# Spreading the construction of the late slot tables over the first turn of the routed expert loop, with separate semaphores for row and expert tables

A Trainium2 kernel in raw Bass, reviewed for correctness before it was run.

## The reference

~~~python
import numpy as np
import jax
import jax.numpy as jnp
def _softmax(x, axis=-1):
    return jax.nn.softmax(x, axis=axis)
def _gelu(x):
    return jax.nn.gelu(x, approximate=True)
def _silu(x):
    return jax.nn.silu(x)
def _sigmoid(x):
    return jax.nn.sigmoid(x)
def _layernorm(x, axis=-1, eps=1e-05):
    m = jnp.mean(x, axis=axis, keepdims=True)
    v = jnp.var(x, axis=axis, keepdims=True)
    return (x - m) / jnp.sqrt(v + eps)
def _scatter_add(tgt, idx, src, axis=0):
    return tgt.at[idx].add(src)
def _segment_sum(src, seg, n):
    return jax.ops.segment_sum(src, seg, n)
kernel_name = 'mk_sandwich_d1_jaxref_r8_1efdc5'
def setup_inputs(seed: int=0):
    np.random.seed(seed)
    _w = jnp.asarray
    def _L0_attn_setup():
        import jax, jax.numpy as jnp
        import numpy as np
        K_DIM = 64
        SQRT_K = float(np.sqrt(K_DIM))
        def build_metric(halves, diagonals_nk):
            H, K = diagonals_nk.shape
            iu, ju = np.triu_indices(K, k=1)
            m = jnp.zeros((H, K, K), dtype=halves.dtype).at[:, iu, ju].set(halves)
            m = m + m.transpose(0, 2, 1)
            d = np.arange(K)
            return m.at[:, d, d].set(diagonals_nk)
        key = jax.random.key(seed)
        ks = jax.random.split(key, 6)
        B, W, C, H = (2, 256, 128, 16)
        K = C // H
        return {'in_sequence_bwc': jax.random.normal(ks[0], (B, W, C), dtype=jnp.float32), 'projection_1nck': jax.random.normal(ks[1], (1, H, C, K), dtype=jnp.float32), 'halves': jax.random.normal(ks[2], (H, K * (K + 1) // 2 - K), dtype=jnp.float32), 'diagonals_nk': jax.random.normal(ks[3], (H, K), dtype=jnp.float32), 'mixer_w': jax.random.normal(ks[4], (C, C), dtype=jnp.float32), 'mixer_b': jax.random.normal(ks[5], (C,), dtype=jnp.float32)}
    _L0_attn_in = _L0_attn_setup()
    def _L0_ffn_setup():
        import jax, jax.numpy as jnp
        import numpy as np
        E = 8
        H = 128
        M = 256
        K = 2
        SE = 1
        BSZ, SEQ = (2, 128)
        W_SCALE = 0.02
        key = jax.random.key(seed)
        ks = jax.random.split(key, 9)
        return {'x': jax.random.normal(ks[0], (BSZ, SEQ, H), jnp.float32), 'gate_w': jax.random.normal(ks[1], (E, H), jnp.float32) * W_SCALE, 'beta': jnp.zeros((E,), jnp.float32), 'gate_proj_w': jax.random.normal(ks[2], (E, H, M), jnp.float32) * W_SCALE, 'up_proj_w': jax.random.normal(ks[3], (E, H, M), jnp.float32) * W_SCALE, 'down_proj_w': jax.random.normal(ks[4], (E, M, H), jnp.float32) * W_SCALE, 'shared_gate_w': jax.random.normal(ks[5], (SE, H, M), jnp.float32) * W_SCALE, 'shared_up_w': jax.random.normal(ks[6], (SE, H, M), jnp.float32) * W_SCALE, 'shared_down_w': jax.random.normal(ks[7], (SE, M, H), jnp.float32) * W_SCALE}
    _L0_ffn_in = _L0_ffn_setup()
    _d = {'L0_attn_in_sequence_bwc': _L0_attn_in['in_sequence_bwc'], 'L0_attn_projection_1nck': _L0_attn_in['projection_1nck'], 'L0_attn_halves': _L0_attn_in['halves'], 'L0_attn_diagonals_nk': _L0_attn_in['diagonals_nk'], 'L0_attn_mixer_w': _L0_attn_in['mixer_w'], 'L0_attn_mixer_b': _L0_attn_in['mixer_b'], 'L0_ffn_gate_w': _L0_ffn_in['gate_w'], 'L0_ffn_beta': _L0_ffn_in['beta'], 'L0_ffn_gate_proj_w': _L0_ffn_in['gate_proj_w'], 'L0_ffn_up_proj_w': _L0_ffn_in['up_proj_w'], 'L0_ffn_down_proj_w': _L0_ffn_in['down_proj_w'], 'L0_ffn_shared_gate_w': _L0_ffn_in['shared_gate_w'], 'L0_ffn_shared_up_w': _L0_ffn_in['shared_up_w'], 'L0_ffn_shared_down_w': _L0_ffn_in['shared_down_w']}
    _x0 = _d['L0_attn_in_sequence_bwc']
    _d['L0_attn_in_sequence_bwc'] = jax.random.normal(jax.random.fold_in(jax.random.key(seed), 1), (2, 2048, 128), dtype=_x0.dtype)
    del _x0
    return _d
def reference(L0_attn_in_sequence_bwc, L0_attn_projection_1nck, L0_attn_halves, L0_attn_diagonals_nk, L0_attn_mixer_w, L0_attn_mixer_b, L0_ffn_gate_w, L0_ffn_beta, L0_ffn_gate_proj_w, L0_ffn_up_proj_w, L0_ffn_down_proj_w, L0_ffn_shared_gate_w, L0_ffn_shared_up_w, L0_ffn_shared_down_w):
    def _L0_attn_ref(in_sequence_bwc, projection_1nck, halves, diagonals_nk, mixer_w, mixer_b):
        import jax, jax.numpy as jnp
        import numpy as np
        K_DIM = 64
        SQRT_K = float(np.sqrt(K_DIM))
        def build_metric(halves, diagonals_nk):
            H, K = diagonals_nk.shape
            iu, ju = np.triu_indices(K, k=1)
            m = jnp.zeros((H, K, K), dtype=halves.dtype).at[:, iu, ju].set(halves)
            m = m + m.transpose(0, 2, 1)
            d = np.arange(K)
            return m.at[:, d, d].set(diagonals_nk)
        B, W, C = in_sequence_bwc.shape
        metric_nkk = build_metric(halves, diagonals_nk)
        proj_nck = projection_1nck[0]
        proj_bnwk = jnp.einsum('bwc,nck->bnwk', in_sequence_bwc, proj_nck)
        pm_bnwk = jnp.einsum('bnwk,nkl->bnwl', proj_bnwk, metric_nkk)
        dots_bnww = jnp.einsum('bnwl,bnvl->bnwv', pm_bnwk, proj_bnwk)
        nudged_bnwk = jnp.einsum('bnwv,bnvk->bnwk', dots_bnww, proj_bnwk)
        nudged_bwc = nudged_bnwk.transpose(0, 2, 1, 3).reshape(B, W, C)
        return nudged_bwc @ mixer_w.T + mixer_b
    def _L0_ffn_ref(x, gate_w, beta, gate_proj_w, up_proj_w, down_proj_w, shared_gate_w, shared_up_w, shared_down_w):
        import jax, jax.numpy as jnp
        import numpy as np
        E = 8
        H = 128
        M = 256
        K = 2
        SE = 1
        BSZ, SEQ = (2, 128)
        W_SCALE = 0.02
        B0, S0, H0 = x.shape
        xt = x.reshape(-1, H0)
        B = xt.shape[0]
        logits = xt @ gate_w.T
        _, idx = jax.lax.top_k(logits + beta, K)
        probs = jax.nn.sigmoid(jnp.take_along_axis(logits, idx, axis=-1))
        c = jnp.zeros((B, E), xt.dtype).at[jnp.arange(B)[:, None], idx].add(probs)
        g = jnp.einsum('bh,ehm->bem', xt, gate_proj_w)
        u = jnp.einsum('bh,ehm->bem', xt, up_proj_w)
        h = jax.nn.silu(g) * u
        eo = jnp.einsum('bem,emh->beh', h, down_proj_w)
        combined = jnp.einsum('beh,be->bh', eo, c)
        sg = jnp.einsum('bh,ehm->bem', xt, shared_gate_w)
        su = jnp.einsum('bh,ehm->bem', xt, shared_up_w)
        sh = jax.nn.silu(sg) * su
        shared_out = jnp.einsum('bem,emh->beh', sh, shared_down_w).sum(axis=1)
        return (combined + shared_out).reshape(B0, S0, H0)
    x = L0_attn_in_sequence_bwc
    x = x + _layernorm(_L0_attn_ref(_layernorm(x, axis=-1), L0_attn_projection_1nck, L0_attn_halves, L0_attn_diagonals_nk, L0_attn_mixer_w, L0_attn_mixer_b), axis=-1)
    x = x + _layernorm(_L0_ffn_ref(_layernorm(x, axis=-1), L0_ffn_gate_w, L0_ffn_beta, L0_ffn_gate_proj_w, L0_ffn_up_proj_w, L0_ffn_down_proj_w, L0_ffn_shared_gate_w, L0_ffn_shared_up_w, L0_ffn_shared_down_w), axis=-1)
    return x
_drawn_inputs = setup_inputs
def setup_inputs(seed=0):
    import zlib
    import numpy as np
    out = dict(_drawn_inputs(seed))
    spreads = {'L0_ffn_beta': (0.0, 0.1)}
    factors = {}
    for name, (base, spread) in spreads.items():
        noise = np.random.default_rng([zlib.crc32(name.encode()), seed]).standard_normal(out[name].shape)
        drawn = base * np.exp(spread * noise) if base else spread * noise
        out[name] = jnp.asarray(drawn.astype(out[name].dtype))
    for name, factor in factors.items():
        out[name] = (out[name] * factor).astype(out[name].dtype)
    return out
~~~

## The kernel before

This version passed the check below.

Parts that the change does not touch are left out, as marked.

~~~python
from contextlib import ExitStack
import concourse.bass as bass
from concourse import mybir
F32 = mybir.dt.float32
F32R = mybir.dt.float32r
BF16 = mybir.dt.bfloat16
I32 = mybir.dt.int32
U32 = mybir.dt.uint32
ALU = mybir.AluOpType
ACT = mybir.ActivationFunctionType
AX = mybir.AxisListType
P = 128
G = 4
EPS = 1e-5
TOPK = 2
def build_sandwich(nc, x, proj, halves, diag, mixer_w, mixer_b, gate_w, beta,
                   wg, wu, wd, sg, su, sd, out):
    B, W, C = x.shape
    H, K = diag.shape
    E, _, M = wg.shape
    MC = M // P
    TPB = W // P
    QS = TPB // G
    STEPS = B * QS
    TILES = B * TPB
    T = B * W
    assert C == P and H * K == P and B == 2 and TOPK * M == 4 * P and STEPS == E
    REGION = T + P
    ROW = P + 4
    EMPTY_REGION = E * REGION
    UNROLL = 12
    SLOTS = (TOPK * T + E * (P - 1)) // P
    TURNS = -(-SLOTS // UNROLL)
    EARLY = 5
    LATE = TURNS * UNROLL - UNROLL
    assert (EARLY * G * P * TOPK - E * (P - 1)) // P >= UNROLL
    NOWHERE = TOPK * T
    SRC = 4
    SENT = 16 * G * TOPK
    x_v = x.rearrange("b (p j) c -> p b j c", p=P)
    out_v = out.rearrange("b (p j) c -> p b j c", p=P)
    with ExitStack() as ctx:
        def sb(name, shape, dt=F32):
            return ctx.enter_context(nc.sbuf_tensor(name, shape, dt))
        def sem(name):
            return ctx.enter_context(nc.semaphore(name))
        rows_d = nc.dram_tensor("expert_rows", [EMPTY_REGION + P, ROW], F32).ap()
        res_d = nc.dram_tensor("expert_results", [TOPK * T, C], F32).ap()
        res_v = res_d.rearrange("(k p t) c -> p k t c", k=TOPK, p=P)
        X = sb("X", [P, B, TPB, C])
        xnT = sb("xnT", [P, B, TPB * P])
        x1 = sb("x1", [P, B, TPB, C])
        DIRECT = STEPS - 2
# ... lines 54 to 80 left out
        WT = sb("WT", [P, P])
# ... lines 82 to 90 left out
        LT = sb("LT", [P, P])
# ... lines 92 to 160 left out
        bank = [ctx.enter_context(nc.psum_tensor(f"bank{i}", [P, 512], F32)) for i in range(8)]
# ... lines 162 to 225 left out
        choose_c = sem("choose_c")
        mask_done = sem("mask_done")
        th_done = sem("th_done")
        prob_c = sem("prob_c")
        prefix_mm = sem("prefix_mm")
        place_c = sem("place_c")
        src_x_done = sem("src_x_done")
        src_done = sem("src_done")
        rows_out = [sem(f"rows_out{u}") for u in range(SRC)]
        gu_mm = sem("gu_mm")
        silu_done = sem("silu_done")
        hid_done = sem("hid_done")
        ysh_mm = sem("ysh_mm")
        ysh_done = sem("ysh_done")
        down_c = sem("down_c")
        gu_hi_done = sem("gu_hi_done")
        gu_lo_done = sem("gu_lo_done")
        empty_out = sem("empty_out")
        pads_out = sem("pads_out")
        tab_c = sem("tab_c")
        pad_ready = sem("pad_ready")
        tables = sem("tables")
        early_c = sem("early_c")
        early_tables = sem("early_tables")
        row_in = [sem(f"row_in{v}") for v in range(UNROLL)]
        rowT_tr = sem("rowT_tr")
        rh_done = sem("rh_done")
        rl_done = sem("rl_done")
        slot_mm = sem("slot_mm")
        slot_silu = sem("slot_silu")
        slot_hid = sem("slot_hid")
        hidT_tr = sem("hidT_tr")
        hidT_done = sem("hidT_done")
        y_mm = sem("y_mm")
        eo_done = sem("eo_done")
        res_out = [sem(f"res_out{v}") for v in range(UNROLL)]
        y_in = [sem(f"y_in{n}") for n in range(STEPS)]
        z0_done = sem("z0_done")
        units = [(n, 0, G) for n in range(STEPS - 1)] + [(STEPS - 1, 0, G // 2), (STEPS - 1, G // 2, G // 2)]
        UNITS = len(units)
        z_mm = sem("z_mm")
        sumsq4_done = sem("sumsq4_done")
        ln4_c = sem("ln4_c")
# ... lines 269 to 272 left out
        def after(eng, s, value):
            if not isinstance(value, int) or value > 0:
                eng.wait_ge(s, value)
        def slots(body, lag, eng):
            for v in range(UNROLL):
                body(0, v)
            with eng.Fori(1, TURNS - 1) as j:
                for v in range(UNROLL):
                    body(j, v)
            for r in range((TURNS - 1) * UNROLL, SLOTS + lag):
                body(r // UNROLL, r % UNROLL)
        def uses(v):
# ... lines 285 to 289 left out
        def tile(t, s, i):
            return t[:, s // QS, s % QS * G + i, :]
        def bc(ap, axis, shape):
            return ap.unsqueeze(axis).to_broadcast(shape)
        @block.sync
        def _(sp):
# ... lines 296 to 302 left out
            sp.dma_start(gw[:], gate_w).then_inc(router_w_in, 16)
            sp.dma_start(beta_bc[:], bc(beta, 0, [P, E])).then_inc(router_w_in, 16)
            sp.dma_start(gu_f[:, E, 0:M], sg[0]).then_inc(shared_in, 16)
            sp.dma_start(gu_f[:, E, M:2 * M], su[0]).then_inc(shared_in, 16)
# ... lines 307 to 311 left out
            sp.wait_ge(route_consts, 1)
            sp.dma_start(rows_d[EMPTY_REGION:EMPTY_REGION + P, :], empty_row[:]).then_inc(empty_out, 16)
            first_row = [sp.alloc_register(f"first_row{v}") for v in range(UNROLL)]
            def load(j, v):
                after(sp, res_out[v], j * 16)
                row = sp.snap(first_row[v], min_val=0, max_val=EMPTY_REGION)
                sp.dma_start(rowt[v][:, :], rows_d[bass.ds(row, P), :]).then_inc(row_in[v], 16)
            def loads(j, n):
                sp.reg_load(first_row[0:n], row_i[0:1, bass.ds(j * UNROLL, n)])
                for v in range(n):
                    load(j, v)
            sp.wait_ge(early_tables, 1)
            for u in range(SRC):
                sp.wait_ge(rows_out[u], SENT * len(range(u, EARLY, SRC)))
            loads(0, UNROLL)
            pad_at = [sp.alloc_register(f"pad_at{e}") for e in range(E)]
            sp.wait_ge(pad_ready, 1)
            sp.reg_load(pad_at, pad_row[0:1, 0:E])
            for e in range(E):
                row = sp.snap(pad_at[e], min_val=0, max_val=EMPTY_REGION)
                sp.dma_start(rows_d[bass.ds(row, P), :], empty_row[:]).then_inc(pads_out, 16)
            sp.wait_ge(tables, 1)
            for u in range(SRC):
                sp.wait_ge(rows_out[u], SENT * STEPS // SRC)
            sp.wait_ge(empty_out, 16)
            sp.wait_ge(pads_out, 16 * E)
            with sp.Fori(1, TURNS - 1) as j:
                loads(j, UNROLL)
            loads(TURNS - 1, SLOTS - (TURNS - 1) * UNROLL)
            for v in range(UNROLL):
                sp.wait_ge(res_out[v], 16 * uses(v))
            for s in range(STEPS):
                sp.dma_start(tiles(first_y, s), res_v[:, 0, s * G:(s + 1) * G, :]).then_inc(y_in[s], 16)
            for n, (s, at, count) in enumerate(units):
                sp.wait_ge(sum_done, n + 1)
                sp.dma_start(tiles(out_v, s)[:, at:at + count], tiles(first_y, s)[:, at:at + count]).then_inc(out_sent, 16)
            sp.wait_ge(out_sent, 16 * UNITS)
        @block.gpsimd
        def _(gp):
            done = [0]
            def link(ins):
                done[0] += 1
                ins.then_inc(pool_chain, 1)
                gp.wait_ge(pool_chain, done[0])
            nc.gpsimd.memset(mhalf[:], -0.5)
# ... lines 357 to 360 left out
            nc.gpsimd.memset(ones_row[:], 1.0)
            nc.gpsimd.tensor_scalar(lower[:], ident[0:2, 0:1], 1.0, None, ALU.subtract)
            nc.gpsimd.tensor_scalar(centre[:], ident[:], 1.0 / P, None, ALU.subtract).then_inc(consts, 1)
            link(nc.gpsimd.memset(headmask[:], 1.0))
            link(nc.gpsimd.affine_select(out=headmask[:], in_=headmask[:], compare_op=ALU.is_ge, fill=0.0,
                                         base=0, pattern=[[-K, H], [0, K]], channel_multiplier=1))
            link(nc.gpsimd.affine_select(out=headmask[:], in_=headmask[:], compare_op=ALU.is_ge, fill=0.0,
                                         base=K - 1, pattern=[[K, H], [0, K]], channel_multiplier=-1))
            nc.gpsimd.memset(mask[:], 0.0)
            nc.gpsimd.iota(iota8[:], pattern=[[1, E]], base=0, channel_multiplier=0,
                           allow_small_or_imprecise_dtypes=True)
            nc.gpsimd.iota(regbase[:], pattern=[[REGION, E]], base=0, channel_multiplier=0,
                           allow_small_or_imprecise_dtypes=True)
            nc.gpsimd.iota(carry[:], pattern=[[REGION, E]], base=0, channel_multiplier=0,
                           allow_small_or_imprecise_dtypes=True)
            nc.gpsimd.memset(upto_e[:], 0.0)
            nc.gpsimd.memset(taken[:], 0.0)
            nc.gpsimd.iota(iota_r[:], pattern=[[P, LATE]], base=0, channel_multiplier=0,
                           allow_small_or_imprecise_dtypes=True)
            nc.gpsimd.iota(ids[:], pattern=[[T, TOPK], [TPB, B], [1, TPB]], base=0, channel_multiplier=TILES)
            for u in range(SRC):
                nc.gpsimd.memset(src[u][:, :, :, P:ROW], 0.0)
            def ln1(s):
                gp.wait_ge(mv1_done, s + 1)
                nc.gpsimd.tensor_scalar(nmean1[:, s, :], mv1[:, s, :, 0], -1.0, None, ALU.mult)
                gp.wait_ge(vpe1_done, s + 1)
                link(nc.gpsimd.tensor_tensor(rstd1[:, s, :], vpe1[:, s, :], mhalf[:, 0, :], ALU.pow))
                nc.gpsimd.tensor_tensor(shift1[:, s, :], nmean1[:, s, :], rstd1[:, s, :],
                                        ALU.mult).then_inc(ln1_done, 1)
            for s in range(QS):
                ln1(s)
            gp.wait_ge(metric_in, 16 * K)
            nc.gpsimd.tensor_tensor(ubig[:].rearrange("p (h k) -> p h k", h=H),
                                    bc(ucomp[:], 1, [P, H, K]), headmask[:], ALU.mult).then_inc(metric_ready, 1)
            link(nc.gpsimd.tensor_scalar(iddiag[:], ident[:], dcomp[:], None, ALU.mult))
            gp.wait_ge(metric_ready, 1)
            nc.gpsimd.tensor_tensor(udiag[:], ubig[:], iddiag[:], ALU.add).then_inc(metric_ready, 1)
# ... lines 398 to 400 left out
            link(nc.gpsimd.affine_select(out=below[:], in_=below[:], compare_op=ALU.is_gt, fill=0.0,
                                         base=0, pattern=[[1, P]], channel_multiplier=-1))
            link(nc.gpsimd.memset(upto[:], 1.0))
            link(nc.gpsimd.affine_select(out=upto[:], in_=upto[:], compare_op=ALU.is_ge, fill=0.0,
                                         base=0, pattern=[[1, E], [-1, E]], channel_multiplier=0))
# ... lines 406 to 408 left out
            def powers(i, lo=0, hi=2):
# ... lines 410 to 417 left out
                if lo == 0:
                    ins.then_inc(rstd3_done, 1)
                else:
                    ins.then_inc(rstd2_done, 1)
            def scatter(i):
                for n in range(G * TOPK):
                    nc.gpsimd.indirect_dma_start(
                        rows_d, bass.IndirectOffsetOnAxis(ap=slot[i % SRC][:, n // TOPK, n % TOPK:n % TOPK + 1], axis=0),
                        src[i % SRC][:, n % TOPK, n // TOPK, :], None).then_inc(rows_out[i % SRC], 16)
            powers(-1, lo=1)
            ln1(QS + 2)
# ... lines 429 to 608 left out
        def _(dve):
            def stats1(s):
# ... lines 611 to 617 left out
                dve.wait_ge(mv1_done, s + 1)
                nc.vector.tensor_scalar(vpe1[:, s, :], mv1[:, s, :, 1], EPS, None, ALU.add).then_inc(vpe1_done, 1)
            def xnT_copy(s):
                dve.wait_ge(gram_tr, s + 1)
                nc.vector.tensor_copy(xnT[:, s // QS, s % QS * G * P:(s % QS + 1) * G * P],
                                      xnT_ps[s % 2][:, :]).then_inc(xnT_done, 1)
            def head_blocks(b):
                dve.wait_ge(chain_mm[b], 2)
                nc.vector.tensor_tensor(Gm[b][:], chain_ps[b], headmask[:].rearrange("p h k -> p (h k)"),
                                        ALU.mult).then_inc(chain_sb[b], 1)
            nc.vector.memset(warm[:], 0.0).then_inc(warm_set, 1)
            for n in range(QS):
# ... lines 630 to 641 left out
            nc.vector.scalar_tensor_tensor(out=bias_2[:], in0=bias_hi[:].bitcast(F32), scalar=lower[:], in1=bias_ps,
                                           op0=ALU.mult, op1=ALU.add).then_inc(bias_ready, 1)
            head_blocks(0)
            stats1(5)
# ... lines 646 to 658 left out
            def residual(i):
# ... lines 660 to 673 left out
                after(dve, rstd3_done, i - 1)
                nc.vector.tensor_scalar(vpe[i % 2][:, 0, :], mv3[i % 2][:, :, 1], EPS, None, ALU.add).then_inc(vpe3_done, 1)
            def normalise(i):
                dve.wait_ge(rstd3_done, i + 1)
                after(dve, rows_out[i % SRC], i // SRC * SENT)
                for n in range(G):
                    nc.vector.tensor_scalar(src[i % SRC][:, 0, n, 0:P], tile(x1, i, n), mv3[i % 2][:, n, 0:1],
                                            rstd[i % 2][:, 0, n:n + 1], ALU.subtract, ALU.mult).then_inc(xt_done, 1)
            def choose(i):
                CH = 3
                def link(ins, n):
                    ins.then_inc(choose_c, 1)
                    dve.wait_ge(choose_c, i * CH + n)
                dve.wait_ge(logits_mm, i + 1)
                nc.vector.tensor_tensor(lgb[:], lg_ps, bc(beta_bc[:], 1, [P, G, E]), ALU.add).then_inc(lgb_done, 1)
                dve.wait_ge(lgb_done, i + 1)
                for n in range(G):
# ... lines 691 to 695 left out
                link(nc.vector.tensor_tensor(chosen[:], iota8[:].unsqueeze(1).unsqueeze(1).to_broadcast([P, G, TOPK, E]),
                                             bc(ix[:, :, 0:TOPK], 3, [P, G, TOPK, E]), ALU.is_equal), 3)
                after(dve, prefix_mm, i)
                nc.vector.tensor_tensor(mask[:, 0:G, :], chosen[:, :, 0, :], chosen[:, :, 1, :],
                                        ALU.add).then_inc(mask_done, 1)
                dve.wait_ge(th_done, i + 1)
                nc.vector.tensor_tensor(picked[:], chosen[:], bc(th[i % 2][:], 2, [P, G, TOPK, E]),
                                        ALU.mult).then_inc(prob_c, 1)
                dve.wait_ge(prob_c, i * 2 + 1)
                nc.vector.tensor_reduce(weight[:], picked[:], axis=AX.X, op=ALU.add).then_inc(prob_c, 1)
            def places(i):
                u = i % SRC
                dve.wait_ge(prefix_mm, i + 1)
                nc.vector.tensor_tensor(place[:], pre_ps[:, 0:G, :], bc(carry[:], 1, [P, G, E]),
                                        ALU.add).then_inc(place_c, 1)
                dve.wait_ge(prob_c, i * 2 + 2)
                nc.vector.tensor_scalar(src[u][:, :, :, P + 1:P + 2].rearrange("p k i a -> p k (i a)"),
                                        weight[:].rearrange("p i k -> p k i"), 0.5, 0.5, ALU.mult, ALU.add)
                dve.wait_ge(place_c, i * 3 + 1)
                nc.vector.tensor_tensor(picked[:], chosen[:], bc(place[:], 2, [P, G, TOPK, E]),
                                        ALU.mult).then_inc(place_c, 1)
                nc.vector.tensor_copy(src[u][:, :, :, P:P + 1].rearrange("p k i a -> p k (i a)").bitcast(I32),
                                      ids[:, :, i // QS, i % QS * G:(i % QS + 1) * G])
                dve.wait_ge(place_c, i * 3 + 2)
                with nc.allow_low_precision(reason="whole numbers below 2 ** 24"):
                    nc.vector.tensor_reduce(slot[u][:], picked[:], axis=AX.X, op=ALU.add).then_inc(src_done, 1)
                nc.vector.tensor_tensor(carry[:], carry[:], pre_ps[:, G, :], ALU.add).then_inc(place_c, 1)
                dve.wait_ge(place_c, i * 3 + 3)
            def hidden(i, a):
                dve.wait_ge(silu_done, i * MC + a + 1)
                nc.vector.tensor_tensor(hT[i][a], silT[a][:], up_ps[a][:, :], ALU.mult).then_inc(hid_done, 1)
            def low(e):
                dve.wait_ge(gu_hi_done, e + 1)
                nc.vector.tensor_tensor(gu_lo[:, e, :], gu_f[:, e, :], gu_hi[:, e, :].bitcast(F32),
                                        ALU.subtract).then_inc(gu_lo_done, 1)
            def early_counts():
                nc.vector.tensor_tensor(cnti[0][:], carry[0:1, :], regbase[0:1, :], ALU.subtract).then_inc(early_c, 1)
            def early_ends():
                n = [1]
                def link(ins):
                    n[0] += 1
                    ins.then_inc(early_c, 1)
                    dve.wait_ge(early_c, n[0])
                dve.wait_ge(early_c, 1)
                link(nc.vector.tensor_scalar(nrows_i[0][:], cnti[0][:], 7, 7, ALU.logical_shift_right,
                                             ALU.logical_shift_left))
                link(nc.vector.tensor_copy(nrows[0][:], nrows_i[0][:]))
                nc.vector.tensor_scalar(step_of[0][:], nrows[0][:], -1.0, float(REGION), ALU.mult, ALU.add)
                link(nc.vector.tensor_tensor(ends8[0][:], upto[:], bc(nrows[0][:], 1, [1, E, E]), ALU.mult))
                nc.vector.tensor_reduce(ends[0][:], ends8[0][:], axis=AX.X, op=ALU.add).then_inc(early_c, 1)
            def early_rows():
                n = [5]
                def link(ins):
                    n[0] += 1
                    ins.then_inc(early_c, 1)
                    dve.wait_ge(early_c, n[0])
                dve.wait_ge(early_c, 5)
                nc.vector.tensor_scalar(upto_e[:, 1:E + 1], ends[0][:], float(UNROLL * P), None, ALU.min)
                link(nc.vector.tensor_tensor(early_past[:], bc(iota_r[:, 0:UNROLL], 2, [1, UNROLL, E]),
                                             bc(ends[0][:], 1, [1, UNROLL, E]), ALU.is_ge))
                nc.vector.tensor_tensor(taken[:, 0:E], upto_e[:, 1:E + 1], upto_e[:, 0:E], ALU.subtract)
                link(nc.vector.tensor_tensor(early_past_s[:], early_past[:], bc(step_of[0][:], 1, [1, UNROLL, E]),
                                             ALU.mult))
                link(nc.vector.tensor_reduce(early_row[:], early_past_s[:], axis=AX.X, op=ALU.add))
                with nc.allow_low_precision(reason="whole numbers below 2 ** 24"):
                    nc.vector.tensor_reduce(exp_i[:, 0:UNROLL], early_past[:], axis=AX.X, op=ALU.add)
                nc.vector.tensor_tensor(row_i[:, 0:UNROLL], early_row[:], iota_r[:, 0:UNROLL],
                                        ALU.add).then_inc(early_tables, 1)
            def make_tables():
                n = [0]
                def link(ins):
                    n[0] += 1
                    ins.then_inc(tab_c, 1)
                    dve.wait_ge(tab_c, n[0])
                nc.vector.tensor_copy(pad_row[:], carry[0:1, :]).then_inc(pad_ready, 1)
                link(nc.vector.scalar_tensor_tensor(out=cnti[1][:], in0=carry[0:1, :], scalar=float(P - 1),
                                                    in1=regbase[0:1, :], op0=ALU.add, op1=ALU.subtract))
                link(nc.vector.tensor_scalar(nrows_i[1][:], cnti[1][:], 7, 7, ALU.logical_shift_right,
                                             ALU.logical_shift_left))
                link(nc.vector.tensor_copy(nrows[1][:], nrows_i[1][:]))
                nc.vector.tensor_scalar(step_of[1][:], nrows[1][:], -1.0, float(REGION), ALU.mult, ALU.add)
                link(nc.vector.tensor_tensor(left[:], nrows[1][:], taken[:, 0:E], ALU.subtract))
                nc.vector.tensor_tensor(step_of[2][:], step_of[1][:], taken[:, 1:E + 1], ALU.add)
                link(nc.vector.tensor_tensor(ends8[1][:], upto[:], bc(left[:], 1, [1, E, E]), ALU.mult))
                link(nc.vector.tensor_reduce(ends[1][:], ends8[1][:], axis=AX.X, op=ALU.add))
                link(nc.vector.tensor_tensor(past, bc(iota_r[:], 2, [1, LATE, E]), bc(ends[1][:], 1, [1, LATE, E]),
                                             ALU.is_ge))
                nc.vector.tensor_tensor(past_s, past, bc(step_of[2][:], 1, [1, LATE, E]), ALU.mult)
                link(nc.vector.tensor_reduce(exp_f[:], past, axis=AX.X, op=ALU.add))
                nc.vector.tensor_scalar(exp_i[:, UNROLL:], exp_f[:], float(E - 1), None, ALU.min)
                link(nc.vector.tensor_reduce(row_f[:], past_s, axis=AX.X, op=ALU.add))
                link(nc.vector.scalar_tensor_tensor(out=row_g[:], in0=row_f[:], scalar=taken[:, 0:1], in1=iota_r[:],
                                                    op0=ALU.add, op1=ALU.add))
                nc.vector.tensor_scalar(row_i[:, UNROLL:], row_g[:], float(EMPTY_REGION), None,
                                        ALU.min).then_inc(tables, 1)
            variance2(0)
            residual(0)
            variance2(1)
            xnT_copy(4)
            normalise(0)
            residual(1)
            variance2(2)
            dve.wait_ge(router_w_in, 32)
            dve.wait_ge(route_consts, 1)
            choose(0)
            xnT_copy(5)
            places(0)
            for i in range(1, STEPS):
                normalise(i)
                if i + 1 < STEPS:
                    residual(i + 1)
                if i >= 2:
                    hidden(i - 2, 0)
                if i + 2 < STEPS:
                    variance2(i + 2)
                if i == 1:
                    xnT_copy(6)
                low(i - 1)
                choose(i)
                if i == 1:
                    xnT_copy(7)
                else:
                    hidden(i - 2, 1)
                places(i)
                if i == 1:
                    head_blocks(1)
                if i == EARLY - 1:
                    early_counts()
                if i == EARLY:
                    early_ends()
                if i == EARLY + 1:
                    early_rows()
            for a in range(MC):
                hidden(STEPS - 2, a)
            make_tables()
            low(STEPS - 1)
            for a in range(MC):
                hidden(STEPS - 1, a)
            def row_low(j, v):
                dve.wait_ge(rh_done, j * UNROLL + v + 1)
                nc.vector.tensor_tensor(rl[v % 4][:], rowT_ps[v % 2][:, 0:P], rh[v % 4][:].bitcast(F32),
                                        ALU.subtract).then_inc(rl_done, 1)
            def routed(j, v):
                r = j * UNROLL + v
                if not isinstance(r, int) or r < SLOTS:
                    dve.wait_ge(slot_silu, r + 1)
                    after(dve, hidT_tr, r - 1)
                    nc.vector.tensor_tensor(hid[v % 2], sgate[v % 2], gu_ps[v % 2][:, M:2 * M],
                                            ALU.mult).then_inc(slot_hid, 1)
                if not isinstance(r, int) or r + 2 < SLOTS:
                    row_low(*unit_at(j, v + 2))
                if not isinstance(r, int) or r >= 2:
                    w = (v - 2) % UNROLL
                    dve.wait_ge(y_mm, r - 1)
                    nc.vector.tensor_scalar(eo[w][:], y_ps[w % 2], rowt[w][:, P + 1:P + 2], None,
                                            ALU.mult).then_inc(eo_done, 1)
            row_low(0, 0)
            row_low(0, 1)
            slots(routed, 2, dve)
            for n in range(UNITS + 3):
                if n < STEPS and n % 2 == 0:
                    dve.wait_ge(y_in[n], 16 * TOPK)
                    nc.vector.tensor_tensor(tiles(first_y, n), tiles(first_y, n), tiles(second_y, n),
                                            ALU.add).then_inc(z0_done, 1)
                if n >= 3:
                    m = n - 3
                    s, at, count = units[m]
                    dve.wait_ge(ln4_c, m * 2 + 2)
                    for i in range(count):
                        last = nc.vector.scalar_tensor_tensor(
                            out=tile(first_y, s, at + i), in0=z_ps[m][:, i * P:(i + 1) * P],
                            scalar=rstd[m % 2][:, 1, i:i + 1], in1=tile(x1, s, at + i), op0=ALU.mult, op1=ALU.add)
                    last.then_inc(sum_done, 1)
        @block.tensor
        def _(pe):
            mm = nc.tensor.matmul
            Wf = Wc[:].rearrange("p h k -> p (h k)")
            def warm_up(n):
# ... lines 874 to 883 left out
            def gram(s):
                b = s // QS
                for i in range(G):
                    pe.wait_ge(xn_done, s * G + i + 1)
                    last = mm(S_ps[b], xn[s % 4][:, i, :], xn[s % 4][:, i, :], start=s % QS == 0 and i == 0,
                              stop=i == G - 1, skip_group_check=True)
                    if s % QS == QS - 1 and i == G - 1:
                        last.then_inc(gram_done, 1)
                    if i == 0:
                        after(pe, xnT_done, s - 1)
                    last = nc.tensor.transpose(xnT_ps[s % 2][:, i * P:(i + 1) * P], xn[s % 4][:, i, :], ident[:])
                last.then_inc(gram_tr, 1)
            def link(b, n, left, right):
                pe.wait_ge(chain_sb[b], n)
                mm(chain_ps[b], left, right, start=True, stop=True).then_inc(chain_mm[b], 1)
            def metric_T():
                pe.wait_ge(metric_ready, 1)
# ... lines 901 to 905 left out
            def attention(i):
# ... lines 907 to 912 left out
                if i >= 2:
                    pe.wait_ge(x1_done, (i - 1) * G)
                mm(attn_ps[i][:, :], ones_r[:], bc(bias_2[:], 1, [2, G, C]), start=True, stop=False,
                   skip_group_check=True)
                for n in range(G):
# ... lines 918 to 956 left out
            def prefix(i):
# ... lines 958 to 960 left out
                for n in range(G):
                    last = mm(pre_ps[:, n + 1:G + 1, :], ones_b[:], bc(mask[:, n, :], 1, [P, G - n, E]),
                              start=False, stop=n == G - 1)
                last.then_inc(prefix_mm, 1)
            def shared(i, a, part):
                if i == 0 and a == 0 and part == 0:
                    pe.wait_ge(shared_in, 48)
                    pe.wait_ge(xnT_done, STEPS)
                if i == 0 and a == 1:
                    for b in range(B):
                        pe.wait_ge(chain_sb[b], 5)
# ... lines 972 to 978 left out
                if part == 1:
                    last.then_inc(gu_mm, 1)
            def shared_down(i):
                if i == 0:
                    pe.wait_ge(down_c, 2)
                pe.wait_ge(hid_done, (i + 1) * MC)
                pe.wait_ge(xT_sb, min(i + 4, STEPS))
                after(pe, ysh_done, i)
                for a in range(MC):
# ... lines 988 to 994 left out
            gram(6)
            gram(7)
            for i in range(1, STEPS):
                if i + 2 < STEPS:
                    attention(i + 2)
                rows_T(i)
                if i >= 2:
                    shared(i - 1, 0, 0)
                logits(i)
                if i >= 3:
                    shared_down(i - 3)
                prefix(i)
                if i == 1:
                    link(1, 1, S_sb[1][:], Wf)
                    link(1, 2, Wf, T1[1][:])
                    link(1, 3, Gm[1][:], mixT[:])
                    link(1, 4, LT[:], R_sb[1][:])
                    shared(0, 0, 0)
                shared(i - 1, 0, 1)
                shared(i - 1, 1, 0)
                shared(i - 1, 1, 1)
            shared_down(STEPS - 3)
            for a in range(MC):
                shared(STEPS - 1, a, 0)
                shared(STEPS - 1, a, 1)
            pe.wait_ge(ysh_done, DIRECT)
            pe.wait_ge(x1_done, STEPS * G)
            pe.wait_ge(hid_done, STEPS * MC)
            pe.wait_ge(place_c, STEPS * 3)
            pe.wait_ge(early_tables, 1)
            pe.wait_ge(gu_lo_done, E)
            pe.wait_ge(down_c, 2 * (E + 1))
            def row_T(j, v):
                pe.wait_ge(row_in[v], j * 16 + 16)
                after(pe, rl_done, j * UNROLL + v - 1)
                nc.tensor.transpose(rowT_ps[v % 2][:, 0:P], rowt[v][:, 0:P], ident[:]).then_inc(rowT_tr, 1)
            own = [pe.alloc_register(f"expert{k}") for k in range(UNROLL + 2)]
            coming = [pe.alloc_register(f"next_expert{k}") for k in range(UNROLL)]
            def expert(v):
                return bass.ds(pe.snap(own[v + 2], min_val=0, max_val=E - 1), 1)
            def block_turns(j):
                for k in range(2):
                    pe.reg_mov(own[k], own[UNROLL + k])
                for k in range(UNROLL):
                    pe.reg_mov(own[k + 2], coming[k])
            def routed(j, v):
                r = j * UNROLL + v
                u = v % 2
                if not isinstance(r, int) or r < SLOTS:
                    e = expert(v)
                    hi, lo = rh[v % 4][:], rl[v % 4][:]
                    pe.wait_ge(rl_done, r + 1)
                    after(pe, slot_hid, r - 1)
                    mm(gu_ps[u][:, :], hi, gu_hi[:, e, :], start=True, stop=False)
                    mm(gu_ps[u][:, :], hi, gu_lo[:, e, :], start=False, stop=False)
                    mm(gu_ps[u][:, :], lo, gu_hi[:, e, :], start=False, stop=True).then_inc(slot_mm, 1)
                if not isinstance(r, int) or r + 2 < SLOTS:
                    row_T(*unit_at(j, v + 2))
                if v == 4 and (not isinstance(j, int) or j + 1 < TURNS):
                    if isinstance(j, int) and j == 0:
                        pe.wait_ge(tables, 1)
                    pe.reg_load(coming, exp_i[0:1, bass.ds((j + 1) * UNROLL, UNROLL)])
                if not isinstance(r, int) or 1 <= r <= SLOTS:
                    w = (v - 1) % 2
                    pe.wait_ge(slot_hid, r)
                    after(pe, hidT_done, r - 2)
                    for a in range(MC):
                        last = nc.tensor.transpose(hidT_ps[w][:, a * P:(a + 1) * P], hid[w][:, a * P:(a + 1) * P],
                                                   ident[:])
                    last.then_inc(hidT_tr, 1)
                if not isinstance(r, int) or r >= 2:
                    e = expert(v - 2)
                    after(pe, eo_done, r - 3)
                    pe.wait_ge(hidT_done, r - 1)
                    for a in range(MC):
                        last = mm(y_ps[u], hidT[u][:, a, :], down[:, e, a, :], start=a == 0, stop=a == MC - 1)
                    last.then_inc(y_mm, 1)
            def block_of(j, n):
                block_turns(j)
                for v in range(n):
                    routed(j, v)
            row_T(0, 0)
            row_T(0, 1)
            for k in range(2):
                pe.reg_mov(own[UNROLL + k], 0)
            pe.reg_load(coming, exp_i[0:1, 0:UNROLL])
            block_of(0, UNROLL)
            with pe.Fori(1, TURNS - 1) as j:
                block_of(j, UNROLL)
            block_of(TURNS - 1, SLOTS - (TURNS - 1) * UNROLL + 2)
            pe.wait_ge(slot_hid, SLOTS)
            pe.wait_ge(hidT_done, SLOTS)
# ... lines 1087 to 1092 left out
            def add_shared(n):
                s, at, count = units[n]
                for i in range(at, at + count):
                    part = z_ps[n][:, (i - at) * P:(i - at + 1) * P]
                    if s < DIRECT:
                        mm(part, yshT[:, s, i * P:(i + 1) * P], ident[:], start=i == at, stop=False,
                           skip_group_check=True)
                        continue
                    for a in range(MC):
                        mm(part, hT[s][a][:, i * P:(i + 1) * P], down[:, E, a, :], start=i == at and a == 0,
                           stop=False, skip_group_check=True)
            for n in range(DIRECT):
                add_shared(n)
            for n, (s, at, count) in enumerate(units):
# ... lines 1107 to 1115 left out
                if n in (1, 3):
                    add_shared(DIRECT + n // 2)
_INS = ["L0_attn_in_sequence_bwc", "L0_attn_projection_1nck", "L0_attn_halves", "L0_attn_diagonals_nk",
        "L0_attn_mixer_w", "L0_attn_mixer_b", "L0_ffn_gate_w", "L0_ffn_beta", "L0_ffn_gate_proj_w",
        "L0_ffn_up_proj_w", "L0_ffn_down_proj_w", "L0_ffn_shared_gate_w", "L0_ffn_shared_up_w",
        "L0_ffn_shared_down_w"]
def kernel(**inputs):
# ... lines 1123 to 1127 left out
    for name in _INS:
        a = np.ascontiguousarray(inputs[name])
        arrays[f"in_{name}"] = a
        args.append(nc.dram_tensor(f"in_{name}", a.shape, mybir.dt.from_np(a.dtype), kind="ExternalInput").ap())
    shape = inputs[_INS[0]].shape
    args.append(nc.dram_tensor("out_0", shape, F32, kind="ExternalOutput").ap())
# ... lines 1134 to 1137 left out
~~~

## The change

The late slot tables (first row and expert number for slots 12 and up) used to be built in one serial chain on the Vector engine before the routed loop began. The change keeps only `last_counts` ahead of the loop and cuts the rest into twelve `table_part` steps. These run at the ends of the first turn's slots, where the Vector engine would otherwise wait on other engines. The `tables` semaphore is split so that the row loads can start at `row_table`, while the Tensor engine picks up its next expert numbers later, at `v == 8`, on `expert_table`. The last `shared_down` also moves behind the final `shared` matmuls.

~~~diff
--- before.py
+++ after.py
@@ -243,9 +243,10 @@
         empty_out = sem("empty_out")
         pads_out = sem("pads_out")
         tab_c = sem("tab_c")
         pad_ready = sem("pad_ready")
-        tables = sem("tables")
+        row_table = sem("row_table")
+        expert_table = sem("expert_table")
         early_c = sem("early_c")
         early_tables = sem("early_tables")
         row_in = [sem(f"row_in{v}") for v in range(UNROLL)]
         rowT_tr = sem("rowT_tr")
@@ -329,9 +330,9 @@
             sp.reg_load(pad_at, pad_row[0:1, 0:E])
             for e in range(E):
                 row = sp.snap(pad_at[e], min_val=0, max_val=EMPTY_REGION)
                 sp.dma_start(rows_d[bass.ds(row, P), :], empty_row[:]).then_inc(pads_out, 16)
-            sp.wait_ge(tables, 1)
+            sp.wait_ge(row_table, 1)
             for u in range(SRC):
                 sp.wait_ge(rows_out[u], SENT * STEPS // SRC)
             sp.wait_ge(empty_out, 16)
             sp.wait_ge(pads_out, 16 * E)
@@ -760,35 +761,48 @@
                 with nc.allow_low_precision(reason="whole numbers below 2 ** 24"):
                     nc.vector.tensor_reduce(exp_i[:, 0:UNROLL], early_past[:], axis=AX.X, op=ALU.add)
                 nc.vector.tensor_tensor(row_i[:, 0:UNROLL], early_row[:], iota_r[:, 0:UNROLL],
                                         ALU.add).then_inc(early_tables, 1)
-            def make_tables():
-                n = [0]
-                def link(ins):
-                    n[0] += 1
-                    ins.then_inc(tab_c, 1)
-                    dve.wait_ge(tab_c, n[0])
+            def last_counts():
                 nc.vector.tensor_copy(pad_row[:], carry[0:1, :]).then_inc(pad_ready, 1)
-                link(nc.vector.scalar_tensor_tensor(out=cnti[1][:], in0=carry[0:1, :], scalar=float(P - 1),
-                                                    in1=regbase[0:1, :], op0=ALU.add, op1=ALU.subtract))
-                link(nc.vector.tensor_scalar(nrows_i[1][:], cnti[1][:], 7, 7, ALU.logical_shift_right,
-                                             ALU.logical_shift_left))
-                link(nc.vector.tensor_copy(nrows[1][:], nrows_i[1][:]))
-                nc.vector.tensor_scalar(step_of[1][:], nrows[1][:], -1.0, float(REGION), ALU.mult, ALU.add)
-                link(nc.vector.tensor_tensor(left[:], nrows[1][:], taken[:, 0:E], ALU.subtract))
-                nc.vector.tensor_tensor(step_of[2][:], step_of[1][:], taken[:, 1:E + 1], ALU.add)
-                link(nc.vector.tensor_tensor(ends8[1][:], upto[:], bc(left[:], 1, [1, E, E]), ALU.mult))
-                link(nc.vector.tensor_reduce(ends[1][:], ends8[1][:], axis=AX.X, op=ALU.add))
-                link(nc.vector.tensor_tensor(past, bc(iota_r[:], 2, [1, LATE, E]), bc(ends[1][:], 1, [1, LATE, E]),
-                                             ALU.is_ge))
-                nc.vector.tensor_tensor(past_s, past, bc(step_of[2][:], 1, [1, LATE, E]), ALU.mult)
-                link(nc.vector.tensor_reduce(exp_f[:], past, axis=AX.X, op=ALU.add))
-                nc.vector.tensor_scalar(exp_i[:, UNROLL:], exp_f[:], float(E - 1), None, ALU.min)
-                link(nc.vector.tensor_reduce(row_f[:], past_s, axis=AX.X, op=ALU.add))
-                link(nc.vector.scalar_tensor_tensor(out=row_g[:], in0=row_f[:], scalar=taken[:, 0:1], in1=iota_r[:],
-                                                    op0=ALU.add, op1=ALU.add))
-                nc.vector.tensor_scalar(row_i[:, UNROLL:], row_g[:], float(EMPTY_REGION), None,
-                                        ALU.min).then_inc(tables, 1)
+                nc.vector.scalar_tensor_tensor(out=cnti[1][:], in0=carry[0:1, :], scalar=float(P - 1),
+                                               in1=regbase[0:1, :], op0=ALU.add, op1=ALU.subtract).then_inc(tab_c, 1)
+            def table_part(n):
+                if n <= 9:
+                    dve.wait_ge(tab_c, n + 1)
+                if n == 0:
+                    nc.vector.tensor_scalar(nrows_i[1][:], cnti[1][:], 7, 7, ALU.logical_shift_right,
+                                            ALU.logical_shift_left).then_inc(tab_c, 1)
+                elif n == 1:
+                    nc.vector.tensor_copy(nrows[1][:], nrows_i[1][:]).then_inc(tab_c, 1)
+                elif n == 2:
+                    nc.vector.tensor_scalar(step_of[1][:], nrows[1][:], -1.0, float(REGION), ALU.mult, ALU.add)
+                    nc.vector.tensor_tensor(left[:], nrows[1][:], taken[:, 0:E], ALU.subtract).then_inc(tab_c, 1)
+                elif n == 3:
+                    nc.vector.tensor_tensor(ends8[1][:], upto[:], bc(left[:], 1, [1, E, E]), ALU.mult).then_inc(tab_c, 1)
+                elif n == 4:
+                    nc.vector.tensor_tensor(step_of[2][:], step_of[1][:], taken[:, 1:E + 1], ALU.add)
+                    nc.vector.tensor_reduce(ends[1][:], ends8[1][:], axis=AX.X, op=ALU.add).then_inc(tab_c, 1)
+                elif n == 5:
+                    nc.vector.tensor_tensor(past, bc(iota_r[:], 2, [1, LATE, E]), bc(ends[1][:], 1, [1, LATE, E]),
+                                            ALU.is_ge).then_inc(tab_c, 1)
+                elif n == 6:
+                    nc.vector.tensor_tensor(past_s, past, bc(step_of[2][:], 1, [1, LATE, E]),
+                                            ALU.mult).then_inc(tab_c, 1)
+                elif n == 7:
+                    nc.vector.tensor_reduce(row_f[:], past_s, axis=AX.X, op=ALU.add).then_inc(tab_c, 1)
+                elif n == 8:
+                    nc.vector.scalar_tensor_tensor(out=row_g[:], in0=row_f[:], scalar=taken[:, 0:1], in1=iota_r[:],
+                                                   op0=ALU.add, op1=ALU.add).then_inc(tab_c, 1)
+                elif n == 9:
+                    nc.vector.tensor_scalar(row_i[:, UNROLL:], row_g[:], float(EMPTY_REGION), None,
+                                            ALU.min).then_inc(row_table, 1)
+                elif n == 10:
+                    nc.vector.tensor_reduce(exp_f[:], past, axis=AX.X, op=ALU.add).then_inc(tab_c, 1)
+                elif n == 11:
+                    dve.wait_ge(tab_c, 11)
+                    nc.vector.tensor_scalar(exp_i[:, UNROLL:], exp_f[:], float(E - 1), None,
+                                            ALU.min).then_inc(expert_table, 1)
             variance2(0)
             residual(0)
             variance2(1)
             xnT_copy(4)
@@ -826,9 +840,9 @@
                 if i == EARLY + 1:
                     early_rows()
             for a in range(MC):
                 hidden(STEPS - 2, a)
-            make_tables()
+            last_counts()
             low(STEPS - 1)
             for a in range(MC):
                 hidden(STEPS - 1, a)
             def row_low(j, v):
@@ -848,8 +862,12 @@
                     w = (v - 2) % UNROLL
                     dve.wait_ge(y_mm, r - 1)
                     nc.vector.tensor_scalar(eo[w][:], y_ps[w % 2], rowt[w][:, P + 1:P + 2], None,
                                             ALU.mult).then_inc(eo_done, 1)
+                if isinstance(j, int) and j == 0:
+                    for n in PARTS[v]:
+                        table_part(n)
+            PARTS = [(0,), (1, 2), (3, 4), (5,), (6,), (7,), (8, 9), (10,), (11,), (), (), ()]
             row_low(0, 0)
             row_low(0, 1)
             slots(routed, 2, dve)
             for n in range(UNITS + 3):
@@ -1012,12 +1030,12 @@
                     shared(0, 0, 0)
                 shared(i - 1, 0, 1)
                 shared(i - 1, 1, 0)
                 shared(i - 1, 1, 1)
-            shared_down(STEPS - 3)
             for a in range(MC):
                 shared(STEPS - 1, a, 0)
                 shared(STEPS - 1, a, 1)
+            shared_down(DIRECT - 1)
             pe.wait_ge(ysh_done, DIRECT)
             pe.wait_ge(x1_done, STEPS * G)
             pe.wait_ge(hid_done, STEPS * MC)
             pe.wait_ge(place_c, STEPS * 3)
@@ -1049,11 +1067,11 @@
                     mm(gu_ps[u][:, :], hi, gu_lo[:, e, :], start=False, stop=False)
                     mm(gu_ps[u][:, :], lo, gu_hi[:, e, :], start=False, stop=True).then_inc(slot_mm, 1)
                 if not isinstance(r, int) or r + 2 < SLOTS:
                     row_T(*unit_at(j, v + 2))
-                if v == 4 and (not isinstance(j, int) or j + 1 < TURNS):
+                if v == 8 and (not isinstance(j, int) or j + 1 < TURNS):
                     if isinstance(j, int) and j == 0:
-                        pe.wait_ge(tables, 1)
+                        pe.wait_ge(expert_table, 1)
                     pe.reg_load(coming, exp_i[0:1, bass.ds((j + 1) * UNROLL, UNROLL)])
                 if not isinstance(r, int) or 1 <= r <= SLOTS:
                     w = (v - 1) % 2
                     pe.wait_ge(slot_hid, r)
~~~

## The check

The check is the build for the chip, then a run in the instruction-level simulator with its race detector on. The run must end, and the outputs must be finite and agree with the reference within bounds. The ways it can end:

A. it passes
B. a data race: two accesses to the same memory (SBUF, PSUM or DRAM) that nothing orders, a PSUM bank conflict among them
C. a semaphore race: a wait that different increments can meet, or an increment or clear that is not ordered with a wait and can change what the wait sees
D. deadlock or hang: instructions wait on each other for ever, whether the build finds the cycle, the simulator stops, or the run times out
E. NaN or inf turns up in an output or on the way
F. wrong values: finite, but they differ from the reference by more than the check allows
G. a read of memory that was never written or still holds another tile's data, or an access out of bounds
H. the build refuses the kernel: no space, an operand or instruction that the hardware rules do not allow, or a check of the builder such as low-precision accumulation
I. the chip stops the program with an error

## The review, before the run

Constants: E = 8, SLOTS = 71, UNROLL = 12, TURNS = 6, LATE = 60, STEPS = 8, DIRECT = 6.

**The `tab_c` chain.** `last_counts` raises it to 1. Parts 0 to 8 each wait for n + 1 and raise it by one, up to 10. Part 9 waits for 10 and signals `row_table`. Part 10 raises it to 11 and part 11 waits for 11. Every wait matches exactly one producer.

Part 10 has no wait of its own. Its input `past` was covered when part 6 waited for 7. `step_of[1]` and `step_of[2]` are issued ahead of an incrementing instruction on the same queue, and that increment is waited for before they are read. Safe.

**`row_table`.** It is signalled at DVE `v = 6`. SP needs it only before the loads of turn 1. The Tensor engine first needs a turn-1 row at r = 10, in `row_T(1, 0)`. No cycle.

**`pad_ready`, `carry`, `taken`.** `carry` is final after `places(7)` waits for `place_c` 24. `taken` was written in `early_rows`. Safe.

**`shared_down(DIRECT - 1)`.** This is the same index, 5, as before. Its waits on `hid_done`, `xT_sb` and `ysh_done` refer to earlier work. The ScalarE order is not shown, so a cycle there cannot be fully excluded, but nothing visible makes one.

**`past` and `past_s`.** They are views whose backing is not shown, and they now live into the routed loop. If they overlaid a loop buffer such as `hid`, there would be a race. This is a residual risk.

**`expert_table`, the place that deserves the least trust.** `PARTS[8]` is `(11,)`, so `exp_i[:, UNROLL:]` is written at the very end of DVE `routed(0, 8)`. The consumer is the Tensor engine's `if v == 8` block in its own `routed(0, 8)`. Both sides at r = 8:

The Vector engine, in order:
- It waits `slot_silu >= 9` and `hidT_tr >= 7`, and writes `hid`.
- It runs `row_low(0, 10)`, which needs `rh_done >= 11`.
- It waits at `dve.wait_ge(y_mm, r - 1)`, that is `y_mm >= 7`.
- Only after that wait come the `eo` write and `table_part(11)`, which raises `expert_table`.

The Tensor engine, in order:
- It runs the three gate/up matmuls, bringing `slot_mm` to 9.
- It runs `row_T(0, 10)`, bringing `rowT_tr` to 11.
- It waits at `pe.wait_ge(expert_table, 1)` and does the `reg_load`.
- It then transposes `hid` of slot 7.
- Last it issues the down matmul of slot 6, whose `last.then_inc(y_mm, 1)` follows.

`y_mm` is first raised at r = 2, so it is r − 1 after trip r. It stands at 6 after r = 7, and only the matmul at the end of r = 8 makes it 7.

That matmul sits behind the wait on `expert_table`. The increment of `expert_table` sits behind the Vector engine's wait for `y_mm >= 7`. Nothing else raises either semaphore.

The visible waits leading there are met. `hidT_tr` is 7 after PE r = 7, and `slot_mm` 9 and `rowT_tr` 11 precede the PE wait. `rl_done >= 9` was met by the Vector engine's r = 7 trip. So both engines should reach these waits and stop, with `expert_table` = 0 and `y_mm` = 6.

The Trainium skill, "Trainium Architecture — The Big Picture", says each engine runs its own instruction stream and synchronises with the others only through semaphores. Nothing lets the down matmul pass the blocked wait.

The old code had no such cycle, because `make_tables` finished before the loop. With part 11 at `v = 7` the Vector engine would need only `y_mm >= 6`, which PE r = 7 supplies before its `v == 8` wait. The table is one slot too late, or the `reg_load` one slot too early.

Chances: A 3%, B 2%, C 1%, D 92%, E 0%, F 1%, G 0%, H 1%, I 0%.

Forecast: D

## The result

The version deadlocked.

~~~text
DeadlockException: Deadlock detected!
simulate(): machine quiescent with 7 timeline(s) still parked — deadlock:
  core 0 I-1445: parked on SemWait { wait: SyncWait { sync_type: semaphore, id: 198, ant_name: Some("hidT_tr"), wait_mode: sem_ge_imm, wait_value: Some(8), wait_reg: None }, receive_overhead_ns: 4 }
  core 0 I-2612: parked on SemWait { wait: SyncWait { sync_type: semaphore, id: 200, ant_name: Some("y_mm"), wait_mode: sem_ge_imm, wait_value: Some(7), wait_reg: None }, receive_overhead_ns: 7 }
  core 0 I-2614: parked on DeviceAcquire { device: Engine { engine: DVE, component: WAIT_STAGE }, role: OTHER, parts: DeviceParts { mask: 65535, mode: 0 } }
  core 0 I-2616: parked on DeviceAcquire { device: Engine { engine: DVE, component: WAIT_STAGE }, role: OTHER, parts: DeviceParts { mask: 65535, mode: 0 } }
  core 0 I-3695: parked on SemWait { wait: SyncWait { sync_type: semaphore, id: 177, ant_name: Some("expert_table"), wait_mode: sem_ge_imm, wait_value: Some(1), wait_reg: None }, receive_overhead_ns: 12 }
  core 0 I-4988: parked on SemWait { wait: SyncWait { sync_type: semaphore, id: 208, ant_name: Some("res_out6"), wait_mode: sem_ge_reg, wait_value: None, wait_reg: Some("SP_tmp_247") }, receive_overhead_ns: 0 }
  core 0 I-849: parked on SemWait { wait: SyncWait { sync_type: semaphore, id: 201, ant_name: Some("eo_done"), wait_mode: sem_ge_imm, wait_value: Some(7), wait_reg: None }, receive_overhead_ns: 8 }
  Core 0: DVE waits for PE, PE waits for DVE.
  The program has branches, so an instruction said to be still to come may never run.
  Core 0: DVE is stuck at I-2612 (TensorScalarPtr, kernel.py:864): y_mm (Sem200) is 6 and must be >= 7. PE I-3717 (Matmult, kernel.py:1088) would add 1, but comes 9 instructions after I-3695, where PE is stuck; 28 more instructions would add to it.
  Core 0: PE is stuck at I-3695 (TensorLoad, kernel.py:1074): expert_table (Sem177) is 0 and must be >= 1. DVE I-2614 (TensorScalarPtr, kernel.py:803) would add 1, but comes 1 instruction after I-2612, where DVE is stuck.
  Core 0: PL is stuck at I-849 (EventSemaphore, just before kernel.py:442): eo_done (Sem201) is 6 and must be >= 7. DVE I-2612 (TensorScalarPtr, kernel.py:864) would add 1, but DVE is stuck at it; 28 more instructions would add to it.
  Core 0: SP is stuck at I-4988 (FusedRegOps, just before kernel.py:319): res_out6 (Sem208) is 0 and must be >= 16. PL I-852 (DMACopy, kernel.py:442) would add 16, but comes 2 instructions after I-849, where PL is stuck; 2 more instructions would add to it.
[cut]
~~~

## The repair

A later version passed the same check. Against the failing version:

~~~diff
--- before.py
+++ after.py
@@ -1062,19 +1062,19 @@
                     e = expert(v)
                     hi, lo = rh[v % 4][:], rl[v % 4][:]
                     pe.wait_ge(rl_done, r + 1)
                     after(pe, slot_hid, r - 1)
                     mm(gu_ps[u][:, :], hi, gu_hi[:, e, :], start=True, stop=False)
                     mm(gu_ps[u][:, :], hi, gu_lo[:, e, :], start=False, stop=False)
                     mm(gu_ps[u][:, :], lo, gu_hi[:, e, :], start=False, stop=True).then_inc(slot_mm, 1)
                 if not isinstance(r, int) or r + 2 < SLOTS:
                     row_T(*unit_at(j, v + 2))
-                if v == 8 and (not isinstance(j, int) or j + 1 < TURNS):
+                if v == 10 and (not isinstance(j, int) or j + 1 < TURNS):
                     if isinstance(j, int) and j == 0:
                         pe.wait_ge(expert_table, 1)
                     pe.reg_load(coming, exp_i[0:1, bass.ds((j + 1) * UNROLL, UNROLL)])
                 if not isinstance(r, int) or 1 <= r <= SLOTS:
                     w = (v - 1) % 2
                     pe.wait_ge(slot_hid, r)
                     after(pe, hidT_done, r - 2)
                     for a in range(MC):
                         last = nc.tensor.transpose(hidT_ps[w][:, a * P:(a + 1) * P], hid[w][:, a * P:(a + 1) * P],
~~~

## Why

The fault is a circular wait between the Vector engine and the Tensor engine at slot 8 of the first turn. Two lines place it: `PARTS = [(0,), (1, 2), (3, 4), (5,), (6,), (7,), (8, 9), (10,), (11,), (), (), ()]` puts part 11 in trip v = 8, and `if v == 8 and (not isinstance(j, int) or j + 1 < TURNS):` puts the wait for its result in trip v = 8 of the Tensor engine.

In the Vector engine's `routed`, the order for r = 8 is:
- the `hid` multiply and `row_low(0, 10)`;
- `dve.wait_ge(y_mm, r - 1)`, that is y_mm >= 7;
- the `eo` write;
- then `table_part(11)`, which raises `expert_table`.

In the Tensor engine's `routed`, the order for r = 8 is:
- the three gate/up matmuls and `row_T(0, 10)`;
- `pe.wait_ge(expert_table, 1)` and the `reg_load`;
- the transposes of `hid`;
- then the down matmuls, ended by `last.then_inc(y_mm, 1)`.

The down matmuls start at r = 2, so after trip r the semaphore `y_mm` stands at r − 1. It is 6 after r = 7 and becomes 7 only at the end of r = 8. So the Vector engine waits before the increment of `expert_table`, and the Tensor engine waits before the increment of `y_mm`. The message shows this: "y_mm (Sem200) is 6 and must be >= 7", and "expert_table (Sem177) is 0 and must be >= 1", each with the missing increment behind the other stuck instruction.

The other stuck engines follow from it. `eo_done` is raised once per trip from r = 2, so its seventh increment is the `eo` write of r = 8. Pool needs that value, and SP needs `res_out6`, which the message says a Pool DMA would raise. The wait on `hidT_tr` for 8 needs the transposes of Tensor trip 8, which stand behind the blocked `expert_table` wait.

In the version before, `make_tables()` stood in full ahead of the Vector engine's loop. The Tensor engine's wait on `tables` could therefore not depend on any trip of that loop. The change made it depend on trip 8.

The repair is one line, `v == 8` to `v == 10`. Tensor trips 8 and 9 now run in full before the wait. Trip 8 raises `y_mm` to 7, the Vector engine leaves its wait, writes `eo`, runs part 11 and raises `expert_table`. What the Tensor engine needs before its wait at r = 10 does not depend on `expert_table`: `rl_done` 11 and `slot_hid` 9 come from Vector trip 8 ahead of its `y_mm` wait. `row_T(1, 0)` needs a row that SP loads after `row_table`, raised in Vector trip 6. The numbers in `coming` are first copied by `block_turns` at the start of the next turn, so loading them at v = 10 is still in time.

This is a cure: the wait stays, and the cycle is gone. Every other part of the change stays in the repaired version, which passed: the part list, the two semaphores and the moved `shared_down`. None of them needed to change.

By the counts, `v == 9` would also break this cycle (not run), as would moving part 11 into Vector trip 7 after part 10 (not run). The runs say nothing about how either choice affects speed.

## On a chip

A chip would hang too: by the code, neither semaphore has another source that could break the cycle. The Trainium skill, "Debugging Trainium Hangs", names an unsatisfiable set of semaphore waits as one cause of a kernel-level hang; no chip run is shown.

## The review in hindsight

The review was right in letter and cause. The deciding step was to write out slot 8 on both engines in code order and then count: "`y_mm` is first raised at r = 2, so it is r − 1 after trip r." From that it predicted `expert_table` = 0 and `y_mm` = 6, the values in the message. It also checked that the visible waits leading there are met, so that the engines really arrive.

One small slip does not touch the result. "`rl_done >= 9` was met by the Vector engine's r = 7 trip" is one trip late: `row_low(0, 0)` and `row_low(0, 1)` come before the loop and trip r adds slot r + 2, so `rl_done` reaches 9 in trip 6.

The risk it left open over the backing of `past` and `past_s` did not show in the repaired run, which passed with the same use of both views.

## What to carry to other kernels

When work is moved from before a loop into its trips, treat each semaphore it raises as produced at an exact place in an exact trip. For each consumer, list what the producer must wait for before that place, and what the consumer still has to issue after its own wait. If the producer needs something that the consumer issues after the wait and nothing else supplies, the two engines stop for good. A consumer in the same trip number is suspect when the moved work sits at the end of the producer's body, behind a wait on that consumer.
